# Graph attention layer followed by a gated mixture-of-experts feed-forward network

A Trainium2 kernel in raw Bass, and a series of changes to it. Each change is traced through the code, then its result is given.

The kernel first normalises `x`, projects it and stores rows of features and attention logits in the DRAM tensor `table`, then works through pairs of 125-node tiles. For each tile Pool gathers 18 rows per partition from `table` into one of four slots of `gath`. ScalarE copies and exponentiates logits, VectorE scales the rows into messages, and TensorE sums them per node with one-hot matrices. A pipeline over pairs runs the expert network of pair `f` beside the edge work of pair `g` and the preparation of pair `a`. Each engine runs its own program, and explicit semaphores order all buffers; a `gath` slot is gathered into again only after `agg_done` or `lo_ready`.

## The inputs

The reference program's inputs, by name, type and shape:

~~~text
x: float32 [6250, 256]
src: int32 [106250]
dst: int32 [106250]
edge_attr3_1x1: float32 [106250, 1, 1]
L0_gnn_W: float32 [256, 256]
L0_gnn_w_att_src: float32 [1, 4, 64]
L0_gnn_w_att_dst: float32 [1, 4, 64]
L0_ffn_Wr: float32 [256, 8]
L0_ffn_br: float32 [8]
L0_ffn_W1: float32 [8, 256, 256]
L0_ffn_b1: float32 [8, 256]
L0_ffn_g1: float32 [8, 256]
L0_ffn_be1: float32 [8, 256]
L0_ffn_m1: float32 [8, 256]
L0_ffn_v1: float32 [8, 256]
L0_ffn_W2: float32 [8, 256, 256]
L0_ffn_b2: float32 [8, 256]
L0_ffn_g2: float32 [8, 256]
L0_ffn_be2: float32 [8, 256]
L0_ffn_m2: float32 [8, 256]
L0_ffn_v2: float32 [8, 256]
L0_ffn_Wo: float32 [8, 256, 256]
L0_ffn_bo: float32 [8, 256]
~~~

## The kernel

This version passes the check below. Parts that the changes do not touch are left out, as marked.

~~~python
from contextlib import ExitStack
import concourse.bass as bass
from concourse import mybir
ALU = mybir.AluOpType
ACT = mybir.ActivationFunctionType
AX = mybir.AxisListType
F32 = mybir.dt.float32
I32 = mybir.dt.int32
U32 = mybir.dt.uint32
F32R = mybir.dt.float32r
BF16 = mybir.dt.bfloat16
P = 128
NT = 125
D = 256
KC = D // P
H = 4
DH = D // H
ROW = D + H
ROWX = ROW + H
TE = 18
WIN = P * TE
TH = TE * H
EX = 8
SLOPE = 0.2
LN_EPS = 1e-5
BN_EPS = 1e-3
BIG = 1e37
TINY = 1e-30
RING = 2
LOW_AT = 12
NORMS = 4
SLOTS = 4
WINS = 4
SEG = 2 * H
NATIVE = 3
FLYING = 2
ROWS_CUT = ((0, 112), (112, NT))
TS = TE + 1
CHUNKS = 4
TC = TE // 2
PARTS = 3
X_GROUPS = (0, 1, 2, 4, 6, 9, 12, 15, 18, 21, 25)
X_AFTER = {0: 5, 3: 6, 6: 7, 9: 8, 12: 9}
FT = 3
class Pair:
    def __init__(self, n):
        self.n, self.half, self.par = n, n // 2, n % 2
        self.win = n % WINS
    def begins(self, d):
        return self.n < d
    def within(self, count):
        return self.n < count
    def tile(self, u):
        return self.n * 2 + u
    def slot(self, u):
        return self.tile(u) % SLOTS
    def __add__(self, d):
        return Pair(self.n + d)
def over_pairs(lo, hi, body):
    for n in range(lo, hi):
        body(Pair(n))
def over_stages(pairs, first, body):
    first(Pair(0))
    for n in range(-1, pairs):
        body(*(Pair(n + d) if 0 <= n + d < pairs else None for d in range(3)))
class Plan:
    def __init__(self, logits, sums, shift_dst, bounds, onehots, residuals, turn, runs=None, low=True):
        self.logits, self.sums, self.shift_dst, self.bounds, self.onehots = logits, sums, shift_dst, bounds, onehots
        self.residuals, self.turn, self.runs, self.low = residuals, turn, runs, low
    def messages(self, s):
        if self.low or self.runs is None:
            return self.sums.get(s + 1, ())
        first = min(self.sums) - 1
        return ((0, 1), (2, 3))[s - first] if first <= s <= first + 1 else ()
SOON = ((2, (0,)), (3, (1,)), (4, (2,)), (5, (3,)))
STEADY = Plan(0, dict(SOON), 1, 3, {3: (0,), 4: (1,), 5: (2,), 6: (3,)}, {5: (0,), 6: (1,)}, 7)
PLANS = {0: Plan(0, dict(SOON), 1, 3, {3: (0,), 4: (1,), 5: (2,), 6: (3,)}, {5: (0,), 6: (1,)}, 6, low=False),
         1: Plan(3, {5: (0,), 6: (1, 2, 3)}, 4, 5, {6: (0,), 7: (1, 2, 3)}, {7: (0, 1)}, 8, runs=2, low=False),
         2: Plan(2, {4: (0, 1), 5: (2, 3)}, 3, 4, {5: (0, 1), 6: (2, 3)}, {5: (0,), 6: (1,)}, 7, runs=1, low=False)}
def plan_of(g):
    return PLANS.get(g.n, STEADY) if g is not None else STEADY
def late(g):
    return g is not None and plan_of(g).runs is not None
def before(f, s, steps):
    return (f, s - steps) if s >= steps else (f + -1, s - steps + EX)
class Chain:
    def __init__(self, eng, sem):
        self.eng, self.sem, self.base, self.count = eng, sem, 0, 0
    def start(self, base):
        self.base, self.count = base, 0
    def did(self, ins):
        ins.then_inc(self.sem, 1)
        self.count += 1
    def settle(self, alone=None):
        self.eng.wait_ge(self.sem, self.base + self.count)
        if alone is not None:
            self.eng.sem_inc(alone, 1)
def gnn_ffn_kernel(nc, x, src, dst, dist, W, att_src, att_dst, Wr, br, W1, b1, g1, be1, m1, v1, W2, b2, g2, be2,
                   m2, v2, Wo, bo, out):
    N = x.shape[0]
    E = src.shape[0]
    TILES = N // NT
    NP = TILES // 2
    EB = E // NT
    assert NP * 2 * NT == N and EB * NT == E and TILES + 1 <= P and NP >= 4
    EPAD = (-(E + WIN)) % P
    PADDED = E + WIN + EPAD
    with ExitStack() as ctx:
        def sb(name, shape, dt=F32):
            return ctx.enter_context(nc.sbuf_tensor(name, shape, dt))
        def bank(name):
            return ctx.enter_context(nc.psum_tensor(name, [P, 512], F32))
        def sem(name):
            return ctx.enter_context(nc.semaphore(name))
        table = nc.dram_tensor("table", [N, ROW], F32, kind="Internal").ap()
        src_pad = nc.dram_tensor("src_pad", [PADDED], I32, kind="Internal").ap()
        dst_pad = nc.dram_tensor("dst_pad", [PADDED + P], I32, kind="Internal").ap()
        dist_pad = nc.dram_tensor("dist_pad", [PADDED], F32, kind="Internal").ap()
        dst_low = nc.dram_tensor("dst_low", [PADDED], BF16, kind="Internal").ap()
        ident = sb("ident", [P, P])
        iota = sb("iota", [P, NT])
        base_i = sb("base_i", [P, TILES], I32)
        base = sb("base", [P, TILES])
        node_i = sb("node_i", [P, TILES], I32)
        node = sb("node", [P, TILES])
        ids_i = sb("ids_i", [P, TILES], I32)
        bound_i = sb("bound_i", [P, 1], I32)
        bound = sb("bound", [P, 1])
        ones = sb("ones", [P, P])
        eps_ln = sb("eps_ln", [P, 1])
        pad_fill = sb("pad_fill", [P, TE], I32)
        neg_fill = sb("neg_fill", [P, TE], I32)
        ids_low = sb("ids_low", [P, TILES], BF16)
        node_low = sb("node_low", [P, TILES])
# ... lines 135 to 145 left out
        edst_parts = sb("edst_parts", [P, PARTS, TILES * H], BF16)
        plan_i = sb("plan_i", [1, P + 1], I32)
        gath = sb("gath", [P, SLOTS, TE, ROW])
        onehot = sb("onehot", [P, CHUNKS, TC, NT], F32R)
        msg_hi = sb("msg_hi", [P, TC, ROW], F32R)
        msg_lo = sb("msg_lo", [P, TC, ROW], F32R)
        onehot_t = sb("onehot_t", [P, 2, WIN], BF16)
        src_win = sb("src_win", [P, WINS, 2, TE], U32)
        dst_win = sb("dst_win", [P, WINS, 2, TE], I32)
        dist_win = sb("dist_win", [P, WINS, 2, TE])
        x_res = sb("x_res", [P, RING, 2, D])
# ... lines 157 to 176 left out
        xT = sb("xT", [P, RING, KC, 2, NT])
        logit_r = sb("logit_r", [P, 2, EX])
        rsub = sb("rsub", [P, 2, EX])
        rexp = sb("rexp", [P, 2, EX])
        rmax = sb("rmax", [P, 2])
        rsum = sb("rsum", [P, 2])
        rinv = sb("rinv", [P, 2])
        gate = sb("gate", [P, RING, 2, EX])
        gate_t = sb("gate_t", [4 * EX, 2, NT], F32R)
        gate_parts = sb("gate_parts", [P, 2, 4, EX], F32R)
        h1 = sb("h1", [P, 2, KC, 2, NT])
        h2 = sb("h2", [P, 2, KC, 2, NT])
        bankA, bankB, bankC = bank("bankA"), bank("bankB"), bank("bankC")
        wgt = bankC[:, 512 - 2 * TH:512].rearrange("p (t h) -> p t h", h=H)
        rel = bankC[:, 256:256 + RING * 2 * TE].rearrange("p (r u t) -> p r u t", r=RING, u=2)
        bankE = [bank("bankE0"), bank("bankE1")]
        bankH1, bankH2, bankY = bank("bankH1"), bank("bankH2"), bank("bankY")
        attn_in, small_in, pads_src = sem("attn_in"), sem("small_in"), sem("pads_src")
        weights_in = sem("weights_in")
        consts = sem("consts")
        dve_step = sem("dve_step")
        fills = sem("fills")
        wx_ready, bn_turned, bn_sum, bn_root, bn_ready = (
            sem("wx_ready"), sem("bn_turned"), sem("bn_sum"), sem("bn_root"), sem("bn_ready"))
        t_x = [sem(f"t_x{i}") for i in range(len(X_GROUPS) - 1)]
        t_var, t_std, t_norm, t_turned, t_xT, t_ft, t_rows = (
            sem("t_var"), sem("t_std"), sem("t_norm"), sem("t_turned"), sem("t_xT"), sem("t_ft"), sem("t_rows"))
        t_kept = sem("t_kept")
        t_stored = [sem(f"t_stored{i}") for i in range(FT)]
        p_all, p_in, p_first, p_coarse, p_block, p_fetched, p_row, p_flag, p_ready = (
            sem("p_all"), sem("p_in"), sem("p_first"), sem("p_coarse"), sem("p_block"), sem("p_fetched"), sem("p_row"),
            sem("p_flag"), sem("p_ready"))
        setup_done = sem("setup_done")
        passed = sem("passed")
        win_in = [sem(f"win_in{i}") for i in range(WINS)]
        x_in = [sem("x_in0"), sem("x_in1")]
        dst_low_in = [sem("dst_low_in0"), sem("dst_low_in1")]
        win_first, low_first = sem("win_first"), sem("low_first")
        low_ready, low_stored = sem("low_ready"), sem("low_stored")
        rows_first = [sem("rows_first0"), sem("rows_first1")]
        row_in = [sem(f"row_in{i}") for i in range(FLYING)]
        esrc_kept, rel_ready = sem("esrc_kept"), sem("rel_ready")
        bounds_turned, bounds_kept = sem("bounds_turned"), sem("bounds_kept")
        runs_ready, runs_turned, carry_ready, carry_back = (
            sem("runs_ready"), sem("runs_turned"), sem("carry_ready"), sem("carry_back"))
        onehot_ready, onehotT_ready, edge_done, ed_ready, parts_ready = (
            sem("onehot_ready"), sem("onehotT_ready"), sem("edge_done"), sem("ed_ready"), sem("parts_ready"))
        logit_ready, ex_ready, msg_ready, hi_ready, lo_ready, agg_done = (
            sem("logit_ready"), sem("ex_ready"), sem("msg_ready"), sem("hi_ready"), sem("lo_ready"), sem("agg_done"))
        var_ready, std_ready, xn_ready, xT_done, xT_ready = (
            sem("var_ready"), sem("std_ready"), sem("xn_ready"), sem("xT_done"), sem("xT_ready"))
        route_done, rsub_ready, rexp_ready, gate_ready, gateT_done, gateT_kept = (
            sem("route_done"), sem("rsub_ready"), sem("rexp_ready"), sem("gate_ready"), sem("gateT_done"),
# ... lines 230 to 235 left out
        table2 = nc.dram_tensor("table2", [N, ROW], F32, kind="Internal").ap()
        CH = -(-E // P)
        gp_rows = gath[:, 0, 0, :]
        gp_acc = gath[:, 0, 1, :]
        gp_res = gath[:, 0, 2, :]
        gp_dst_row = gath[:, 1, 0, 0:P].bitcast(I32)
        gp_away = gath[:, 1, 1, 0:P]
        gp_val = gath[:, 1, 2:4, :].rearrange("p a c -> p (a c)")[:, 0:H * P].rearrange("p (h e) -> p h e", h=H)
# ... lines 244 to 248 left out
        gp_src = sb("gp_src", [P, 1], U32)
        gp_dst = sb("gp_dst", [P, 1], I32)
        gp_dist = sb("gp_dist", [P, 1])
        gp_rel = sb("gp_rel", [P, 1])
# ... lines 253 to 261 left out
        MAX_STEPS, SUM_STEPS, TILE_STEPS = 3, 5, 5
        def general(eng, path):
            eng.wait_ge(p_ready, 1)
            flag = eng.value_load(plan_i[0:1, P:P + 1], min_val=0, max_val=2 * P)
            with eng.If(flag > 0):
                path()
        xnt = x1
        bn_cols = xn[:].rearrange("p u d -> p (u d)")[:, 0:2 * 5 * EX * KC].rearrange("p (l k c) -> p l k c", l=2, k=5)
        edst_rest = z[:].rearrange("p k c -> p (k c)")[:, 0:TILES * H]
        low_i = ed[:].rearrange("p s t -> p (s t)")[:, 0:2 * TILES].bitcast(I32).rearrange("p (k a) -> p k a", k=2)
        prep = onehot_t[:].rearrange("p u w -> p (u w)").bitcast(F32)
        setup = gath[:].rearrange("p r t c -> p (r t c)")
        x_first = x_res
        XALL = SLOTS * TE * ROW - (NP - 2) * 2 * D
        x_all = setup[:, XALL:SLOTS * TE * ROW]
        taken = 0
        def area(size):
            nonlocal taken
            taken += size
            assert taken <= XALL
            return setup[:, taken - size:taken]
        ft_rows = area(FT * 2 * ROW).rearrange("p (r u c) -> p r u c", r=FT, u=2)
        dst_all, dst_prev, blk = (area(EB).bitcast(I32) for _ in range(3))
        scr = area(EB)
        dst_and, dst_bf = prep[:, 0:EB].bitcast(I32), prep[:, EB:EB + EB // 2].bitcast(BF16)
        iota_i = prep[:, 1280:1280 + NT].bitcast(I32)
        wx = h2[:].rearrange("p b c u n -> p (b c u n)")[:, 0:KC * ROWX].rearrange("p (k c) -> p k c", k=KC)
        bn_rows = area(2 * P).rearrange("p (l c) -> p l c", l=2)
# ... lines 290 to 292 left out
        h1_flat = h1[:].rearrange("p b c u n -> p (b c u n)")[0:4 * EX, :]
        bo_four, bo_low, bo_i = h1_flat[:, 0:D], h1_flat[:, D:2 * D], h1_flat[:, 2 * D:2 * D + 2].bitcast(I32)
        bo_high = onehot[:, 1, :, :].rearrange("p t n -> p (t n)")[0:4 * EX, 0:D]
        J = TILES + 1
        blk_i = sb("blk_i", [P, 1], I32)
        plan_cols = sb("plan_cols", [P, 5])
        coarse, fine, startf, blkf, bad1 = (plan_cols[:, i:i + 1] for i in range(5))
        first_dst = prep[:, 2048:2048 + J]
        x_pairs = x.rearrange("(g u p) d -> g p u d", u=2, p=NT)
        out_pairs = out.rearrange("(g u p) d -> g p u d", u=2, p=NT)
        table_pairs = table.rearrange("(g u p) d -> g p u d", u=2, p=NT)
        block = ctx.enter_context(nc.Block())
        PER_WIN = 16 * 6
        PER_ROWS = 16 * TE
        def load_x(eng, k):
            lo, hi = X_GROUPS[k:k + 2]
            for p0, p1 in ROWS_CUT:
                if hi <= 2:
                    target = x_first[p0:p1, lo, :, :]
                else:
                    target = x_all[p0:p1, (lo - 2) * 2 * D:(hi - 2) * 2 * D].rearrange("p (k d) -> p k d", d=D)
                eng.dma_start(target, x.rearrange("(k p) d -> p k d", p=NT)[p0:p1, lo * 2:hi * 2, :]).then_inc(t_x[k], 16)
        def load_window(eng, g):
            for u in range(2):
                first = eng.value_load(plan_i[0:1, bass.ds(g.tile(u), 1)], min_val=0, max_val=E)
                for buf, dram, off in ((src_win, src_pad.bitcast(U32), 0), (dst_win, dst_pad, 1), (dist_win, dist_pad, 0)):
                    eng.dma_start(buf[:, g.win, u, :], dram[bass.ds(first + off, WIN)].rearrange("(p t) -> p t", t=TE)
                                  ).then_inc(win_first if g.begins(1) else win_in[g.win], 16)
        def window_here(eng, g):
            if g.begins(1):
                eng.wait_ge(win_first, PER_WIN)
            else:
                eng.wait_ge(win_in[g.win], (g.n // WINS + (g.win > 0)) * PER_WIN)
        def load_low(eng, a, u):
            first = eng.value_load(plan_i[0:1, bass.ds(a.tile(u), 1)], min_val=0, max_val=E)
            eng.dma_start(onehot_t[:, u, :], dst_low[bass.ds(first, WIN)].rearrange("(a t) -> a t", a=1).broadcast_to([P, WIN])
                          ).then_inc(low_first if a.begins(1) else dst_low_in[u], 16)
        @block.sync
        def _(sp):
# ... lines 332 to 336 left out
            def store_rows(g):
                sp.wait_ge(t_kept, g.n * 2 + 2)
                for p0, p1 in ROWS_CUT:
                    sp.dma_start(table_pairs[g.n, p0:p1], ft_rows[p0:p1, g.n % FT, :, :]).then_inc(t_stored[g.n % FT], 16)
                if g.n in X_AFTER:
                    load_x(sp, X_AFTER[g.n])
# ... lines 343 to 348 left out
            def load_weights():
                for buf, dram in ((w1, W1), (w2, W2), (wo, Wo)):
                    for q in range(4):
                        sp.dma_start(buf[:, q * 4:q * 4 + 4, :], dram.rearrange("e (c k) n -> k (e c) n", k=P)[:, q * 4:q * 4 + 4, :]
                                     ).then_inc(weights_in, 16)
            def all_stored(eng):
                for r in range(FT):
                    eng.wait_ge(t_stored[r], 32 * len(range(r, NP, FT)))
# ... lines 357 to 378 left out
            def load_res(g):
                sp.dma_start(x_res[0:NT, g.par, :, :], x_pairs[g.n]).then_inc(x_in[g.par], 16)
            def load_dst_low(a, u):
                sp.wait_ge(edge_done, a.tile(u) - 1)
                load_low(sp, a, u)
            def store(f):
                sp.wait_ge(y_added, f.n * EX + EX)
                sp.dma_start(out_pairs[f.n], x1[0:NT, f.par, :, :]).then_inc(out_stored[f.par], 16)
# ... lines 387 to 390 left out
            def first(a):
                load_dst_low(a + 1, 0)
                load_dst_low(a + 1, 1)
                load_weights()
# ... lines 395 to 412 left out
        def _(pool):
# ... lines 414 to 419 left out
            pool.wait_ge(consts, 3)
            pool.affine_select(out=ident[:], in_=ident[:], compare_op=ALU.is_equal, fill=0.0, base=0,
                               pattern=[[1, P]], channel_multiplier=-1).then_inc(consts, 1)
            pool.iota(iota_i[:], [[1, NT]], base=0, channel_multiplier=0).then_inc(consts, 1)
            pool.iota(base_i[:], [[NT, TILES]], base=0, channel_multiplier=0).then_inc(consts, 1)
            pool.iota(node_i[:], [[NT, TILES]], base=0, channel_multiplier=1).then_inc(consts, 1)
            pool.iota(ids_i[:], [[1, TILES]], base=0, channel_multiplier=TILES).then_inc(consts, 1)
            pool.iota(bound_i[:], [[1, 1]], base=0, channel_multiplier=NT).then_inc(consts, 1)
            pool.iota(bo_i, [[EX, 2]], base=0, channel_multiplier=1).then_inc(consts, 1)
            pool.dma_start(wr[:], Wr.rearrange("(c k) e -> k c e", k=P)).then_inc(small_in, 16)
            pool.dma_start(br_all[:], br.rearrange("(a e) -> a e", a=1).broadcast_to([P, EX])).then_inc(small_in, 16)
# ... lines 431 to 440 left out
            pool.dma_start(src_pad[E:E + WIN].rearrange("(a b) -> a b", a=P), pad_fill[:, 0:TE]).then_inc(pads_src, 16)
            pool.dma_start(dist_pad[E:E + WIN].rearrange("(a b) -> a b", a=P).bitcast(I32), pad_fill[:, 0:TE]).then_inc(pads_src, 16)
            pool.dma_start(dst_pad[1 + E:1 + E + WIN].rearrange("(a b) -> a b", a=P), neg_fill[:, 0:TE]).then_inc(pads_src, 16)
            pool.dma_start(dst_pad[0:1].rearrange("(a b) -> a b", a=1), neg_fill[0:1, 0:1]).then_inc(pads_src, 16)
# ... lines 445 to 472 left out
                    pool.wait_ge(sum_free, j * CH + CH + 1)
                    pool.sem_inc(passed, 1)
                    pool.inc_swdge_sem([max_in, max_rows, sum_in, sum_rows], [32 * CH, 16 * CH, 64 * CH, 16 * CH], mode="sub")
                    pool.nop().then_inc(tile_go, 1)
                pool.wait_ge(setup_done, 1)
            general(pool, path)
            load_window(pool, Pair(0))
            pool.wait_ge(low_stored, 48)
            for u in range(2):
                load_low(pool, Pair(0), u)
            for r in range(FT):
                pool.wait_ge(t_stored[r], 32 * len(range(r, NP, FT)))
            def gather(g):
                window_here(pool, g)
                for u in range(2):
                    for t in range(TE):
                        if t % TC == 0:
                            c = 2 * u + t // TC
                            if 2 <= g.n < 2 + NATIVE:
                                pool.wait_ge(agg_done, (g.n - 2) * CHUNKS + c + 1)
                            elif g.n >= 2 + NATIVE:
                                pool.wait_ge(lo_ready, (g.n - 2 - NATIVE) * CHUNKS + c + 1)
                        row = (g.n - 1) * 2 * TE + u * TE + t
                        if row >= FLYING:
                            pool.wait_ge(row_in[row % FLYING], row // FLYING * 16)
                        pool.indirect_dma_start(gath[:, g.slot(u), t, :], None, table,
                                                bass.IndirectOffsetOnAxis(src_win[:, g.win, u, t:t + 1], 0)
                                                ).then_inc(rows_first[u] if g.begins(1) else row_in[row % FLYING], 16)
            over_pairs(0, NP, gather)
        @block.tensor
        def _(pe):
            pe.wait_ge(consts, 10)
            t_bank = (bankE, [bankB, bankY])
            def turn_x(g):
                pe.wait_ge(t_norm, g.n * 2 + 2)
                if not g.begins(1):
                    pe.wait_ge(t_xT, g.n)
                for u in range(2):
                    for c in range(KC):
                        mm = pe.transpose(bankA[:, (u * KC + c) * NT:(u * KC + c + 1) * NT],
# ... lines 513 to 544 left out
            def turn_bounds(f, a):
                pe.wait_ge(rel_ready, a.n + 1)
                if f is not None:
                    pe.wait_ge(gateT_kept, f.n + 1)
                for k in range(2):
                    mm = pe.transpose((bankH1 if a.begins(1) else bankA)[0:SEG, k * P:(k + 1) * P], bounds[:, k, :, :].rearrange("p u h -> p (u h)"), ident[:, :])
                mm.then_inc(bounds_turned, 1)
            def turn_runs(a):
                pe.wait_ge(runs_ready, a.n + 1)
                pe.transpose(bankC[0:SEG, 0:P], prefix[:, :, TE - 1], ident[:, :])
                pe.transpose(bankC[0:SEG, P:2 * P], suffix[:, :, 0], ident[:, :]).then_inc(runs_turned, 1)
            def turn_carry(a):
                pe.wait_ge(carry_ready, a.n + 1)
                for k in range(2):
                    mm = pe.transpose(bankC[:, k * SEG:(k + 1) * SEG], row_max[:, k * P:(k + 1) * P], ident[0:SEG, 0:SEG])
                mm.then_inc(carry_back, 1)
            def to_edges(a):
                if a.begins(1):
                    pe.wait_ge(parts_ready, 1)
                else:
                    pe.wait_ge(ed_ready, a.n)
                for u in range(2):
                    pe.wait_ge(onehotT_ready, a.tile(u) + 1)
                    for t in range(TE):
                        mm = pe.matmul(bankB[:, 0:PARTS * SEG * TE].rearrange("p (k s t) -> p k s t", k=PARTS, t=TE)[:, :, u * H:(u + 1) * H, t],
                                       onehot_t[0:NT, u, t:WIN:TE], edst_parts[0:NT, :, a.tile(u) * H:(a.tile(u) + 1) * H],
# ... lines 571 to 574 left out
            def aggregate(g, c):
# ... lines 576 to 578 left out
                if g.begins(NATIVE):
                    pe.wait_ge(msg_ready, g.n * CHUNKS + c + 1)
                    u, cols = c // 2, (c % 2) * TC
                    for t in range(TC):
                        mm = pe.matmul(bankE[u][0:NT, 0:ROW], onehot[:, c, t, :].bitcast(F32), gath[:, g.slot(u), cols + t, :],
                                       start=(cols + t == 0), stop=(cols + t == TE - 1))
                    mm.then_inc(agg_done, 1)
# ... lines 586 to 601 left out
            def route(g):
                pe.wait_ge(xT_ready, g.n + 1)
                for u in range(2):
                    for c in range(KC):
                        mm = pe.matmul(bankA[0:NT, u * EX:(u + 1) * EX], xT[:, g.par, c, u, :], wr[:, c, :],
                                       start=(c == 0), stop=(c == KC - 1))
                mm.then_inc(route_done, 1)
            def turn_gate(f):
                pe.wait_ge(gate_ready, f.n + 1)
                for u in range(2):
                    mm = pe.transpose(bankA[0:4 * EX, 256 + u * NT:256 + (u + 1) * NT],
                                      gate_parts[0:NT, u, :, :].rearrange("n k e -> n (k e)").bitcast(F32), ident[0:NT, 0:NT])
                mm.then_inc(gateT_done, 1)
            def out_bias(f):
                pe.wait_ge(gateT_kept, f.n + 1)
                if f.begins(1):
                    pe.wait_ge(bo_ready, 1)
                for u in range(2):
                    mm = pe.matmul(bankE[u][0:NT, 0:D], gate_t[:, u, :], bo_rows[:, :], start=True, stop=True)
                mm.then_inc(bias_done, 1)
# ... lines 622 to 638 left out
            def layer2(f, e, between):
                pe.wait_ge(h1_kept, f.n * EX + e + 1)
                if e or not f.begins(1):
                    pe.wait_ge(h2_kept, f.n * EX + e)
                layer(w2, e, lambda c: h1[:, e % 2, c, :, :].rearrange("p u n -> p (u n)"), bankH2, between).then_inc(h2_done, 1)
# ... lines 644 to 654 left out
            def nothing():
                pass
# ... lines 657 to 670 left out
                def between():
                    for _ in range(2):
                        next(small, None)
# ... lines 674 to 727 left out
        def _(act):
            act.dma_start(wx[:, :, 0:D], W.rearrange("(c k) n -> k c n", k=P)).then_inc(attn_in, 16)
            act.dma_start(att[:, 0, :], att_src.rearrange("a h c -> a (h c)").broadcast_to([P, D])).then_inc(attn_in, 16)
            act.dma_start(att[:, 1, :], att_dst.rearrange("a h c -> a (h c)").broadcast_to([P, D])).then_inc(attn_in, 16)
            act.wait_ge(consts, 3)
            t_bank = (bankE, [bankB, bankY])
            def root(g):
                act.wait_ge(t_var, g.n + 1)
                act.activation(t_root[0:NT, g.n % NORMS, :], t_mv[0:NT, g.n % NORMS, :, 1], ACT.Sqrt, bias=eps_ln[0:NT, :]).then_inc(t_std, 1)
# ... lines 737 to 758 left out
                if g.n == 14:
                    act.wait_ge(bn_sum, 1)
                    act.activation(bn_cols[:, :, 4, :], bn_cols[:, :, 4, :], ACT.Sqrt).then_inc(bn_root, 1)
            over_pairs(2, NP, turn)
            for n in (NP - 2, NP - 1):
                keep_xT(Pair(n))
                keep_rows(Pair(n - 1))
            keep_rows(Pair(NP - 1))
            def keep_esrc(a):
                if not a.begins(1):
                    act.wait_ge(logit_ready, a.n)
                for u in range(2):
                    if a.begins(1):
                        act.wait_ge(rows_first[u], PER_ROWS)
                    else:
                        for i in range(FLYING):
                            act.wait_ge(row_in[i], (a.tile(u) - 1) * TE // FLYING * 16)
                    ins = act.activation(esrc[:, u * H:(u + 1) * H, 0:TE], gath[:, a.slot(u), :, D:ROW].rearrange("p t h -> p h t"), ACT.Copy)
                ins.then_inc(esrc_kept, 1)
            def keep_bounds(a):
                act.wait_ge(bounds_turned, a.n + 1)
                act.activation(bound_row[:].rearrange("r k e -> r (k e)"), (bankH1 if a.begins(1) else bankA)[0:SEG, 0:2 * P], ACT.Copy).then_inc(bounds_kept, 1)
            def keep_high(g, c):
                act.wait_ge(msg_ready, g.n * CHUNKS + c + 1)
                act.wait_ge(agg_done, g.n * CHUNKS + c)
                cols = (c % 2) * TC
                act.activation(msg_hi[:], gath[:, g.slot(c // 2), cols:cols + TC, :], ACT.Copy).then_inc(hi_ready, 1)
            def exp_logits(g):
                act.wait_ge(logit_ready, g.n + 1)
                for u in range(2):
                    ins = act.activation(gath[:, g.slot(u), :, D:ROW], lz[:, u * H:(u + 1) * H, :].rearrange("p h t -> p t h"), ACT.Exp)
                ins.then_inc(ex_ready, 1)
            def root1(g, u):
                act.wait_ge(var_ready, g.n * 2 + u + 1)
                act.activation(std[0:NT, u:u + 1], mv[0:NT, u, 1:2], ACT.Sqrt, bias=eps_ln[0:NT, :]).then_inc(std_ready, 1)
            def keep_x1T(g):
                act.wait_ge(xT_done, g.n + 1)
                act.activation(xT[:, g.par, :, :, :].rearrange("p c u n -> p (c u n)"), bankA[:, 0:2 * KC * NT], ACT.Copy).then_inc(xT_ready, 1)
            def exp_route(f):
                act.wait_ge(rsub_ready, f.n + 1)
                act.activation(rexp[0:NT, :, :], rsub[0:NT, :, :], ACT.Exp).then_inc(rexp_ready, 1)
            def keep_gate(f):
                act.wait_ge(gateT_done, f.n + 1)
                act.activation(gate_t[:].rearrange("e u n -> e (u n)"), bankA[0:4 * EX, 256:256 + 2 * NT], ACT.Copy).then_inc(gateT_kept, 1)
            def relu(f, e, l, done, target, source):
                act.wait_ge(done, f.n * EX + e + 1)
                kept = h1_kept if l == 0 else h2_kept
                for hc in range(KC):
                    ins = act.activation(target[:, e % 2, hc, :, :].rearrange("p u n -> p (u n)"),
# ... lines 808 to 811 left out
            def relu1(f, e):
                if e >= 2 or not f.begins(1):
                    act.wait_ge(h2_done, f.n * EX + e - 1)
                relu(f, e, 0, h1_done, h1, bankH1)
            def relu2(f, e):
                if e >= 2 or not f.begins(1):
                    act.wait_ge(y_done, f.n * EX + e - 1)
                relu(f, e, 1, h2_done, h2, bankH2)
            def first(a):
                keep_bounds(a)
                keep_esrc(a)
            def body(f, g, a):
                plan = plan_of(g)
                for s in range(EX + 1):
# ... lines 826 to 831 left out
                        exp_route(f)
                    if a is not None and s == plan.bounds:
                        keep_bounds(a)
                    if a is not None and not late(a) and s == 6:
                        keep_esrc(a)
                    if g is not None and s == max(plan.residuals):
                        root1(g, 0)
                        root1(g, 1)
                    if g is not None and s == plan.turn:
                        keep_x1T(g)
                    if run and (s >= 1 or not f.begins(1)):
                        relu2(*before(f, s, 1))
                    if run and s == 1:
                        keep_gate(f)
                    if late(g) and s == plan.runs:
                        keep_esrc(g)
                    if late(g) and s == plan.logits:
                        exp_logits(g)
                    if g is not None and plan.low:
                        for c in plan.sums.get(s + 1, ()):
                            keep_high(g, c)
            def path():
                with act.Fori(0, TILES) as j:
                    with act.Fori(0, CH) as i:
                        act.wait_ge(sum_logit, j * CH + i + 1)
                        act.activation(gp_rows[:, D:ROW], gp_l, ACT.Exp).then_inc(sum_ex, 1)
# ... lines 858 to 862 left out
        def _(dve):
            own = Chain(dve, dve_step)
            dve.wait_ge(consts, 10)
            own.did(dve.tensor_copy(iota[:], iota_i[:]))
            own.did(dve.tensor_copy(base[:], base_i[:]))
            own.did(dve.tensor_copy(node[:], node_i[:]))
            own.did(dve.tensor_copy(bound[:], bound_i[:]))
# ... lines 870 to 878 left out
            def x_of(g, u):
                if g.begins(2):
                    return x_first[0:NT, g.par, u, :]
                return x_all[0:NT, bass.ds((g.n - 2) * 2 * D + u * D, D)]
            def moments(g):
                if not g.begins(1):
                    dve.wait_ge(t_var, g.n)
                dve.wait_ge(t_x[max(k for k in range(len(X_GROUPS)) if X_GROUPS[k] <= g.n)], 32)
                for u in range(2):
                    ins = dve.bn_stats(stats[0:NT, u, :], x_of(g, u))
                own.did(ins)
                own.settle()
                for u in range(2):
                    ins = dve.bn_aggr(t_mv[0:NT, g.n % NORMS, u, :], stats[0:NT, u, :])
                ins.then_inc(t_var, 1)
            def norm(g):
                dve.wait_ge(t_std, g.n + 1)
                own.did(dve.reciprocal(t_root[0:NT, g.n % NORMS, :], t_root[0:NT, g.n % NORMS, :]))
                own.settle()
                if not g.begins(2):
                    dve.wait_ge(t_turned, g.n - 1)
                for u in range(2):
                    dve.tensor_scalar(xnt[0:NT, g.par, u, :], x_of(g, u), t_mv[0:NT, g.n % NORMS, u, 0:1],
                                      t_root[0:NT, g.n % NORMS, u:u + 1], ALU.subtract, ALU.mult).then_inc(t_norm, 1)
            def normalise(g):
                moments(g)
                norm(g + -2)
            moments(Pair(0))
            moments(Pair(1))
            norm(Pair(0))
            norm(Pair(1))
            dve.wait_ge(attn_in, 48)
            for c in range(KC):
                for k in range(2):
                    own.did(dve.tensor_tensor(att_prod, wx[:, c, 0:D], att[:, k, :], ALU.mult))
                    own.settle()
                    ins = dve.tensor_reduce(wx[:, c, D + k * H:D + (k + 1) * H],
                                            att_prod.rearrange("p (h c) -> p h c", h=H), AX.X, ALU.add)
                    if c == KC - 1 and k == 1:
                        ins.then_inc(wx_ready, 1)
                    else:
                        own.did(ins)
                        own.settle()
            def aside(n):
                if n == 3:
                    dve.wait_ge(p_all, 32)
                    dve.tensor_copy(first_dst[0:NT, :], dst_all[0:NT, 0:1].broadcast_to([NT, J])).then_inc(p_first, 1)
                if n == 6:
                    dve.wait_ge(p_coarse, 1)
                    own.did(dve.tensor_scalar(scr[0:J, 0:NT], bankH1[0:J, 0:NT], bound[0:J, :], None, ALU.is_lt, ALU.add,
                                              accum_out=coarse[0:J, :]))
                    own.settle()
                    own.did(dve.tensor_scalar(blkf[0:J, :], coarse[0:J, :], -1.0, 0.0, ALU.add, ALU.max))
                    own.settle()
                    dve.tensor_copy(blk_i[0:J, :], blkf[0:J, :]).then_inc(p_block, 1)
                if n == 8:
                    own.did(dve.tensor_scalar(dst_and[0:NT, :], dst_all[0:NT, :], 255, None, ALU.bitwise_and))
                if n == 9:
                    own.settle()
                    dve.tensor_copy(dst_bf[0:NT, :], dst_and[0:NT, :]).then_inc(low_ready, 1)
                if n == 10:
                    dve.wait_ge(p_in, 32)
                    own.did(dve.tensor_tensor(scr[0:NT, :], dst_prev[0:NT, :], dst_all[0:NT, :], ALU.is_gt))
                if n == 11:
                    own.settle()
                    own.did(dve.tensor_reduce(bad1[0:NT, :], scr[0:NT, :], AX.X, ALU.max))
                if n == 12:
                    dve.wait_ge(p_fetched, 16)
                    own.did(dve.tensor_scalar(scr[0:J, :], blk[0:J, :], bound[0:J, :], None, ALU.is_lt))
                if n == 13:
                    own.settle()
                    own.did(dve.tensor_reduce(fine[0:J, :], scr[0:J, :], AX.X, ALU.add))
                    own.settle()
                    own.did(dve.scalar_tensor_tensor(startf[0:J, :], blkf[0:J, :], float(EB), fine[0:J, :], ALU.mult, ALU.add))
                    own.settle()
                    dve.nop().then_inc(p_row, 1)
                if n == 14:
                    dve.wait_ge(bn_turned, 1)
                    own.did(dve.tensor_copy(bn_cols[:].rearrange("p l k c -> p (l k c)"), bankC[:, 0:2 * 5 * EX * KC]))
                    own.settle()
                    dve.tensor_scalar(bn_cols[:, :, 4, :], bn_cols[:, :, 4, :], BN_EPS, None, ALU.add).then_inc(bn_sum, 1)
                    own.did(dve.tensor_scalar(bo_i, bo_i, EX, None, ALU.bitwise_and))
# ... lines 961 to 998 left out
            def normalise_and_plan(g):
                normalise(g)
                aside(g.n)
            moments(Pair(2))
            moments(Pair(3))
            aside(3)
            over_pairs(4, NP, normalise_and_plan)
            norm(Pair(NP - 2))
            norm(Pair(NP - 1))
            def path():
                mine = Chain(dve, gp_dve)
# ... lines 1010 to 1012 left out
                with dve.Fori(0, TILES) as j:
# ... lines 1014 to 1020 left out
                    with dve.Fori(0, CH) as i:
# ... lines 1022 to 1028 left out
                        mine.settle()
                        mine.did(dve.tensor_reduce(gp_cmax[0:NT], gp_val[0:NT], AX.X, ALU.max))
                        mine.settle()
                        dve.tensor_tensor(gp_nmax[0:NT], gp_nmax[0:NT], gp_cmax[0:NT], ALU.max).then_inc(max_free, 1)
                        dve.wait_ge(max_free, j * CH + i + 2)
                    mine.start(tile_base + CH * MAX_STEPS + 1)
# ... lines 1035 to 1077 left out
            def shift_dst(a):
                window_here(dve, a)
                here = rel[:, a.par, :, :]
                for u in range(2):
                    own.did(dve.tensor_scalar(here[:, u, :], dst_win[:, a.win, u, :], base[:, a.tile(u):a.tile(u) + 1], None, ALU.subtract))
# ... lines 1083 to 1098 left out
            def flat(buf):
                return buf.rearrange("p s t -> p (s t)")
            def runs(a):
                dve.wait_ge(esrc_kept, a.n + 1)
                own.settle()
                dve.tensor_tensor_scan(flat(prefix[:]), reset[:, 0:SEG * TS], flat(esrc), -BIG, ALU.add, ALU.max)
                dve.tensor_tensor_scan(flat(suffix[:])[:, ::-1], reset[:, 1:SEG * TS + 1][:, ::-1], flat(esrc)[:, ::-1], -BIG, ALU.add, ALU.max
                                       ).then_inc(runs_ready, 1)
# ... lines 1107 to 1115 left out
            def edge_sum(a):
                dve.wait_ge(edge_done, a.n * 2 + 2)
                dve.tensor_reduce(ed[:].rearrange("p s t -> p (s t)"),
                                  bankB[:, 0:PARTS * SEG * TE].rearrange("p (k c) -> p c k", k=PARTS), AX.X, ALU.add).then_inc(ed_ready, 1)
            def make_onehot(a, c):
                u, cols, order = c // 2, (c % 2) * TC, a.n * CHUNKS + c
                if order >= CHUNKS:
                    dve.wait_ge(agg_done, order + 1 - CHUNKS)
                dve.tensor_tensor(onehot[:, c, :, :], iota[:].unsqueeze(1).broadcast_to([P, TC, NT]),
                                  rel[:, a.par, u, cols:cols + TC].unsqueeze(2).broadcast_to([P, TC, NT]), ALU.is_equal).then_inc(onehot_ready, 1)
            def make_onehot_t(g, u):
# ... lines 1127 to 1130 left out
                dve.tensor_scalar(onehot_t[0:NT, u, :], onehot_t[0:NT, u, :], node_low[0:NT, g.tile(u):g.tile(u) + 1], None,
# ... lines 1132 to 1148 left out
            def weigh(g):
                dve.wait_ge(ex_ready, g.n + 1)
                for u in range(2):
                    own.did(dve.tensor_tensor(wgt[:, u * TE:(u + 1) * TE, :], gath[:, g.slot(u), :, D:ROW],
                                              dist_win[:, g.win, u, :].unsqueeze(2).broadcast_to([P, TE, H]), ALU.mult))
                own.settle()
            def messages(g, c):
                u, cols = c // 2, (c % 2) * TC
                rows = gath[:, g.slot(u), cols:cols + TC, 0:D].rearrange("p t (h c) -> p t h c", h=H)
                dve.tensor_tensor(rows, rows, wgt[:, u * TE + cols:u * TE + cols + TC, :].unsqueeze(3).broadcast_to([P, TC, H, DH]),
                                  ALU.mult).then_inc(msg_ready, 1)
            def low_part(g, c):
                dve.wait_ge(hi_ready, (g.n - NATIVE) * CHUNKS + c + 1)
                whole = gath[:, g.slot(c // 2), (c % 2) * TC:(c % 2 + 1) * TC, :]
                dve.tensor_tensor(msg_lo[:], whole, msg_hi[:].bitcast(F32), ALU.subtract).then_inc(lo_ready, 1)
# ... lines 1164 to 1181 left out
            def norm1(g, u):
                dve.wait_ge(std_ready, g.n * 2 + u + 1)
                own.did(dve.reciprocal(rstd[0:NT, u:u + 1], std[0:NT, u:u + 1]))
                own.settle()
                dve.tensor_scalar(xn[0:NT, u, :], x1[0:NT, g.par, u, :], mv[0:NT, u, 0:1], rstd[0:NT, u:u + 1],
                                  ALU.subtract, ALU.mult).then_inc(xn_ready, 1)
# ... lines 1188 to 1210 left out
            def add_bias(f):
                dve.wait_ge(bias_done, f.n + 1)
                for u in range(2):
                    ins = dve.tensor_tensor(x1[0:NT, f.par, u, :], bankE[u][0:NT, 0:D], x1[0:NT, f.par, u, :], ALU.add)
                ins.then_inc(bias_added, 1)
# ... lines 1216 to 1316 left out
INS = ["x", "src", "dst", "edge_attr3_1x1", "L0_gnn_W", "L0_gnn_w_att_src", "L0_gnn_w_att_dst", "L0_ffn_Wr", "L0_ffn_br",
       "L0_ffn_W1", "L0_ffn_b1", "L0_ffn_g1", "L0_ffn_be1", "L0_ffn_m1", "L0_ffn_v1", "L0_ffn_W2", "L0_ffn_b2",
       "L0_ffn_g2", "L0_ffn_be2", "L0_ffn_m2", "L0_ffn_v2", "L0_ffn_Wo", "L0_ffn_bo"]
def kernel(**inputs):
# ... lines 1321 to 1325 left out
    for name in INS:
        a = np.ascontiguousarray(inputs[name])
        arrays[f"in_{name}"] = a
        args.append(nc.dram_tensor(f"in_{name}", a.shape, mybir.dt.from_np(a.dtype), kind="ExternalInput").ap())
    out = nc.dram_tensor("out", arrays["in_x"].shape, F32, kind="ExternalOutput").ap()
# ... lines 1331 to 1333 left out
~~~

## The check

Each version is built for the chip and then run in the instruction-level simulator with its race detector on. The run must end, and the outputs must be finite and agree with the reference within bounds. A version can fail by a data race (a PSUM bank conflict among them), a semaphore race, a deadlock, NaN or inf, wrong values, a read of memory that it has not written, or a refusal by the build. The simulator fills memory that was never written with NaN and refuses most reads of bytes that still belong to an earlier tile.

## Change 1, to the kernel above

~~~diff
--- before.py
+++ after.py
@@ -213,7 +213,6 @@
         dst_low_in = [sem("dst_low_in0"), sem("dst_low_in1")]
         win_first, low_first = sem("win_first"), sem("low_first")
         low_ready, low_stored = sem("low_ready"), sem("low_stored")
-        rows_first = [sem("rows_first0"), sem("rows_first1")]
         row_in = [sem(f"row_in{i}") for i in range(FLYING)]
         esrc_kept, rel_ready = sem("esrc_kept"), sem("rel_ready")
         bounds_turned, bounds_kept = sem("bounds_turned"), sem("bounds_kept")
@@ -303,7 +302,6 @@
         table_pairs = table.rearrange("(g u p) d -> g p u d", u=2, p=NT)
         block = ctx.enter_context(nc.Block())
         PER_WIN = 16 * 6
-        PER_ROWS = 16 * TE
         def load_x(eng, k):
             lo, hi = X_GROUPS[k:k + 2]
             for p0, p1 in ROWS_CUT:
@@ -492,12 +490,12 @@
                                 pool.wait_ge(agg_done, (g.n - 2) * CHUNKS + c + 1)
                             elif g.n >= 2 + NATIVE:
                                 pool.wait_ge(lo_ready, (g.n - 2 - NATIVE) * CHUNKS + c + 1)
-                        row = (g.n - 1) * 2 * TE + u * TE + t
+                        row = g.tile(u) * TE + t
                         if row >= FLYING:
                             pool.wait_ge(row_in[row % FLYING], row // FLYING * 16)
                         pool.indirect_dma_start(gath[:, g.slot(u), t, :], None, table,
                                                 bass.IndirectOffsetOnAxis(src_win[:, g.win, u, t:t + 1], 0)
-                                                ).then_inc(rows_first[u] if g.begins(1) else row_in[row % FLYING], 16)
+                                                ).then_inc(row_in[row % FLYING], 16)
             over_pairs(0, NP, gather)
         @block.tensor
         def _(pe):
@@ -768,11 +766,8 @@
                 if not a.begins(1):
                     act.wait_ge(logit_ready, a.n)
                 for u in range(2):
-                    if a.begins(1):
-                        act.wait_ge(rows_first[u], PER_ROWS)
-                    else:
-                        for i in range(FLYING):
-                            act.wait_ge(row_in[i], (a.tile(u) - 1) * TE // FLYING * 16)
+                    for i in range(FLYING):
+                        act.wait_ge(row_in[i], (a.tile(u) + 1) * TE // FLYING * 16)
                     ins = act.activation(esrc[:, u * H:(u + 1) * H, 0:TE], gath[:, a.slot(u), :, D:ROW].rearrange("p t h -> p h t"), ACT.Copy)
                 ins.then_inc(esrc_kept, 1)
             def keep_bounds(a):
~~~

The change drops `rows_first` and counts every gathered row, the first pair's included, on the two `row_in` semaphores by global row number. Two things are to be checked: whether the counts `keep_esrc` awaits on `row_in` are reached only when all rows of that tile are in `gath`, and whether `gather`'s wait leaves at most one gather in flight per `row_in` semaphore.

`gather` numbers every row as `g.tile(u) * TE + t` and adds 16 to `row_in[row % FLYING]`. `TE` is 18, so each tile puts 9 gathers on each of the two semaphores. `keep_esrc` waits on both for `(a.tile(u) + 1) * TE // FLYING * 16`: 144 for tile 0, 288 for tile 1, 144(k + 1) for tile k. That is every increment of the rows up to the tile's last. The next rows, 18(k + 1) and 18(k + 1) + 1, themselves wait for 144(k + 1) before they are issued, so no later row can fill the count.

Before row r, `gather` waits for `row // FLYING * 16` on semaphore r % 2. The earlier rows there are r - 2, r - 4 and so on, r // 2 of them, so the wait asks for all their increments. Rows 0 and 1 skip it; row 2 awaits the 16 of row 0. The Trainium skill's page "DMA: Bandwidth & Descriptors" states that only the full 16 means the data has landed. With one gather open per semaphore, each awaited count names definite rows.

Verdict: it passes the check.

Result: the version passed the check.

## Change 2, on top of change 1

~~~diff
--- before.py
+++ after.py
@@ -33,7 +33,6 @@
 WINS = 4
 SEG = 2 * H
 NATIVE = 3
-FLYING = 2
 ROWS_CUT = ((0, 112), (112, NT))
 TS = TE + 1
 CHUNKS = 4
@@ -186,6 +185,7 @@
         gate_parts = sb("gate_parts", [P, 2, 4, EX], F32R)
         h1 = sb("h1", [P, 2, KC, 2, NT])
         h2 = sb("h2", [P, 2, KC, 2, NT])
+        beat = sb("beat", [P, NT], I32)
         bankA, bankB, bankC = bank("bankA"), bank("bankB"), bank("bankC")
         wgt = bankC[:, 512 - 2 * TH:512].rearrange("p (t h) -> p t h", h=H)
         rel = bankC[:, 256:256 + RING * 2 * TE].rearrange("p (r u t) -> p r u t", r=RING, u=2)
@@ -213,7 +213,8 @@
         dst_low_in = [sem("dst_low_in0"), sem("dst_low_in1")]
         win_first, low_first = sem("win_first"), sem("low_first")
         low_ready, low_stored = sem("low_ready"), sem("low_stored")
-        row_in = [sem(f"row_in{i}") for i in range(FLYING)]
+        rested = sem("rested")
+        rows_in = [sem(f"rows_in{i}") for i in range(SLOTS)]
         esrc_kept, rel_ready = sem("esrc_kept"), sem("rel_ready")
         bounds_turned, bounds_kept = sem("bounds_turned"), sem("bounds_kept")
         runs_ready, runs_turned, carry_ready, carry_back = (
@@ -302,6 +303,7 @@
         table_pairs = table.rearrange("(g u p) d -> g p u d", u=2, p=NT)
         block = ctx.enter_context(nc.Block())
         PER_WIN = 16 * 6
+        PER_ROWS = 16 * TE
         def load_x(eng, k):
             lo, hi = X_GROUPS[k:k + 2]
             for p0, p1 in ROWS_CUT:
@@ -480,6 +482,10 @@
                 load_low(pool, Pair(0), u)
             for r in range(FT):
                 pool.wait_ge(t_stored[r], 32 * len(range(r, NP, FT)))
+            def rest(row):
+                if row > 2 * TE:
+                    pool.wait_ge(rested, row - 2 * TE)
+                pool.iota(beat[:], [[1, NT]], base=0, channel_multiplier=0).then_inc(rested, 1)
             def gather(g):
                 window_here(pool, g)
                 for u in range(2):
@@ -490,12 +496,11 @@
                                 pool.wait_ge(agg_done, (g.n - 2) * CHUNKS + c + 1)
                             elif g.n >= 2 + NATIVE:
                                 pool.wait_ge(lo_ready, (g.n - 2 - NATIVE) * CHUNKS + c + 1)
-                        row = g.tile(u) * TE + t
-                        if row >= FLYING:
-                            pool.wait_ge(row_in[row % FLYING], row // FLYING * 16)
+                        if not g.begins(1):
+                            rest(g.tile(u) * TE + t)
                         pool.indirect_dma_start(gath[:, g.slot(u), t, :], None, table,
                                                 bass.IndirectOffsetOnAxis(src_win[:, g.win, u, t:t + 1], 0)
-                                                ).then_inc(row_in[row % FLYING], 16)
+                                                ).then_inc(rows_in[g.slot(u)], 16)
             over_pairs(0, NP, gather)
         @block.tensor
         def _(pe):
@@ -766,8 +771,7 @@
                 if not a.begins(1):
                     act.wait_ge(logit_ready, a.n)
                 for u in range(2):
-                    for i in range(FLYING):
-                        act.wait_ge(row_in[i], (a.tile(u) + 1) * TE // FLYING * 16)
+                    act.wait_ge(rows_in[a.slot(u)], (a.tile(u) // SLOTS + 1) * PER_ROWS)
                     ins = act.activation(esrc[:, u * H:(u + 1) * H, 0:TE], gath[:, a.slot(u), :, D:ROW].rearrange("p t h -> p h t"), ACT.Copy)
                 ins.then_inc(esrc_kept, 1)
             def keep_bounds(a):
@@ -836,6 +840,8 @@
                         keep_x1T(g)
                     if run and (s >= 1 or not f.begins(1)):
                         relu2(*before(f, s, 1))
+                    if f is not None and g is not None and s == max(plan.residuals):
+                        root1(g, 1)
                     if run and s == 1:
                         keep_gate(f)
                     if late(g) and s == plan.runs:
@@ -898,13 +904,8 @@
             def normalise(g):
                 moments(g)
                 norm(g + -2)
-            moments(Pair(0))
-            moments(Pair(1))
-            norm(Pair(0))
-            norm(Pair(1))
-            dve.wait_ge(attn_in, 48)
-            for c in range(KC):
-                for k in range(2):
+            def attention(k):
+                for c in range(KC):
                     own.did(dve.tensor_tensor(att_prod, wx[:, c, 0:D], att[:, k, :], ALU.mult))
                     own.settle()
                     ins = dve.tensor_reduce(wx[:, c, D + k * H:D + (k + 1) * H],
@@ -914,6 +915,13 @@
                     else:
                         own.did(ins)
                         own.settle()
+            moments(Pair(0))
+            norm(Pair(0))
+            dve.wait_ge(attn_in, 48)
+            attention(0)
+            attention(1)
+            moments(Pair(1))
+            norm(Pair(1))
             def aside(n):
                 if n == 3:
                     dve.wait_ge(p_all, 32)
~~~

The change counts rows per slot on `rows_in`, paces gathers with an iota counted on `rested`, adds a `root1(g, 1)` call, and reorders the first moments, norms and attention products. Two things are to be checked: whether `std_ready` orders every write of `std` against `norm1`'s reads, and whether `rows_in` reaches `keep_esrc`'s count only when that tile's rows are in `gath`.

In the body with `f = Pair(0)` and `g = Pair(1)`, `max(plan.residuals)` is 7. At step 7 ScalarE issues `root1(g, 0)` and `root1(g, 1)`, then `relu2`, then the added `root1(g, 1)`. Both `root1(g, 1)` calls write `std[0:NT, 1:2]`. The first signals completion through `std_ready`. The waits before the second are `var_ready` >= 4, which the first already passed, and `h2_done` and `y_done` in `relu2`, which count pair 0's expert layers. None follows from the first write's completion, so the two writes of `std` are unordered: a data race.

The count drifts as well. Pair 0 gives 2 increments and pair 1 gives 3, so `norm1(Pair(2), 0)`, waiting for 5, can pass before pair 2's `std` is written. That would harm a chip too, but it lies one body later, so the double write is met first.

On `rows_in`, a tile's 18 gathers give 288, and `keep_esrc` awaits whole multiples of 288. The slot's next tile waits for `agg_done` or `lo_ready`, both behind the older tile's `exp_logits`, so this place holds.

Verdict: it fails with a data race.

Result: the version failed with a data race.

~~~text
RaceCondition: Single-core race (core 0)
WRITE(std) without proper synchronization with prior op WRITE(std) which is Activation instruction #200, but this WRITE is only synchronized with Activation instructions through #196.
Prior Instruction I-14338 : ACT Activation wait:S[var_ready]>=4 out=[dt.float32@std_set+1:[[2, 125], [1, 1]]] in=[dt.float32@mv_set+3:[[4, 125], [1, 1]], dt.float32@eps_ln_set:[[1, 125], [1, 1]], 1, 0] func=ActivationFunctionType.Sqrt  update:S[std_ready]++1
Current Instruction I-14344 : ACT Activation wait:S[var_ready]>=4 out=[dt.float32@std_set+1:[[2, 125], [1, 1]]] in=[dt.float32@mv_set+3:[[4, 125], [1, 1]], dt.float32@eps_ln_set:[[1, 125], [1, 1]], 1, 0] func=ActivationFunctionType.Sqrt  update:S[std_ready]++1
~~~

## Change 3, on top of change 1

~~~diff
--- before.py
+++ after.py
@@ -33,7 +33,6 @@
 WINS = 4
 SEG = 2 * H
 NATIVE = 3
-FLYING = 2
 ROWS_CUT = ((0, 112), (112, NT))
 TS = TE + 1
 CHUNKS = 4
@@ -186,6 +185,7 @@
         gate_parts = sb("gate_parts", [P, 2, 4, EX], F32R)
         h1 = sb("h1", [P, 2, KC, 2, NT])
         h2 = sb("h2", [P, 2, KC, 2, NT])
+        beat = sb("beat", [P, NT], I32)
         bankA, bankB, bankC = bank("bankA"), bank("bankB"), bank("bankC")
         wgt = bankC[:, 512 - 2 * TH:512].rearrange("p (t h) -> p t h", h=H)
         rel = bankC[:, 256:256 + RING * 2 * TE].rearrange("p (r u t) -> p r u t", r=RING, u=2)
@@ -213,7 +213,8 @@
         dst_low_in = [sem("dst_low_in0"), sem("dst_low_in1")]
         win_first, low_first = sem("win_first"), sem("low_first")
         low_ready, low_stored = sem("low_ready"), sem("low_stored")
-        row_in = [sem(f"row_in{i}") for i in range(FLYING)]
+        rested = sem("rested")
+        rows_in = [sem(f"rows_in{i}") for i in range(SLOTS)]
         esrc_kept, rel_ready = sem("esrc_kept"), sem("rel_ready")
         bounds_turned, bounds_kept = sem("bounds_turned"), sem("bounds_kept")
         runs_ready, runs_turned, carry_ready, carry_back = (
@@ -302,6 +303,7 @@
         table_pairs = table.rearrange("(g u p) d -> g p u d", u=2, p=NT)
         block = ctx.enter_context(nc.Block())
         PER_WIN = 16 * 6
+        PER_ROWS = 16 * TE
         def load_x(eng, k):
             lo, hi = X_GROUPS[k:k + 2]
             for p0, p1 in ROWS_CUT:
@@ -480,6 +482,8 @@
                 load_low(pool, Pair(0), u)
             for r in range(FT):
                 pool.wait_ge(t_stored[r], 32 * len(range(r, NP, FT)))
+            def rest():
+                pool.iota(beat[:], [[1, NT]], base=0, channel_multiplier=0)
             def gather(g):
                 window_here(pool, g)
                 for u in range(2):
@@ -490,12 +494,11 @@
                                 pool.wait_ge(agg_done, (g.n - 2) * CHUNKS + c + 1)
                             elif g.n >= 2 + NATIVE:
                                 pool.wait_ge(lo_ready, (g.n - 2 - NATIVE) * CHUNKS + c + 1)
-                        row = g.tile(u) * TE + t
-                        if row >= FLYING:
-                            pool.wait_ge(row_in[row % FLYING], row // FLYING * 16)
+                        if not g.begins(1):
+                            rest()
                         pool.indirect_dma_start(gath[:, g.slot(u), t, :], None, table,
                                                 bass.IndirectOffsetOnAxis(src_win[:, g.win, u, t:t + 1], 0)
-                                                ).then_inc(row_in[row % FLYING], 16)
+                                                ).then_inc(rows_in[g.slot(u)], 16)
             over_pairs(0, NP, gather)
         @block.tensor
         def _(pe):
@@ -766,8 +769,7 @@
                 if not a.begins(1):
                     act.wait_ge(logit_ready, a.n)
                 for u in range(2):
-                    for i in range(FLYING):
-                        act.wait_ge(row_in[i], (a.tile(u) + 1) * TE // FLYING * 16)
+                    act.wait_ge(rows_in[a.slot(u)], (a.tile(u) // SLOTS + 1) * PER_ROWS)
                     ins = act.activation(esrc[:, u * H:(u + 1) * H, 0:TE], gath[:, a.slot(u), :, D:ROW].rearrange("p t h -> p h t"), ACT.Copy)
                 ins.then_inc(esrc_kept, 1)
             def keep_bounds(a):
~~~

The change counts gathered rows on one `rows_in` semaphore per slot and replaces the wait before each later gather with an iota into `beat`. Two things are to be checked: whether successive iota writes of `beat` are ordered against each other, and whether `rows_in` reaches the count `keep_esrc` awaits only when all rows of that tile are in `gath`.

For `Pair(1)`, `window_here` waits once, before the loops, and the `agg_done` and `lo_ready` waits begin at `g.n` 2. So at `t = 0` Pool issues an iota over all of `beat`, then a gather, and at `t = 1` another iota over the same 128 by 125 elements. The iota in `rest` has no `then_inc`, and the gather between them signals only `rows_in`, which says nothing of the iota.

The Trainium skill's page "GPSIMD Engine Reference" states that completion gates only what waits on the instruction's semaphore and does not hold back the next Pool instruction. The second write of `beat` is therefore unordered against the first: a data race. A chip would not be harmed, since each core serves the same 16 partitions of both iotas in turn and both write equal values.

On `rows_in`, each tile adds 18 * 16 = 288 to its slot's semaphore, and `keep_esrc` awaits `(a.tile(u) // SLOTS + 1) * PER_ROWS`, every increment so far. The slot's next tile waits for `agg_done` or `lo_ready`, which follow the older tile's `exp_logits`, so this count holds.

Verdict: it fails with a data race.

Result: the version failed with a data race.

~~~text
RaceCondition: Single-core race (core 0)
WRITE(beat) without proper synchronization with prior op WRITE(beat) which is Pool instruction #89, but this WRITE is only synchronized with Pool instructions through #18.
Prior Instruction I-2149 :  PL Iota wait:S[win_in1]>=96 out=[dt.int32@beat_set:[[125, 128], [1, 125]]] pattern=[[1, 125]] base=0 channel_multiplier=0 
Current Instruction I-2153 :  PL Iota out=[dt.int32@beat_set:[[125, 128], [1, 125]]] pattern=[[1, 125]] base=0 channel_multiplier=0 
~~~
